# A change to a kernel

A Trainium2 kernel in raw Bass. Each change is traced through the code before it is run; then its result is given, and at the end why.

## The inputs

From the reference program:

~~~python
kernel_name = 'mk_seq_preln_d1_jaxref_r8_515cb0'
~~~

The reference program's inputs, by name, type and shape:

~~~text
L0_attn_x: float32 [8, 512, 256]
L0_attn_Wq: float32 [256, 256]
L0_attn_bq: float32 [256]
L0_attn_Wk: float32 [64, 256]
L0_attn_bk: float32 [64]
L0_attn_Wv: float32 [64, 256]
L0_attn_bv: float32 [64]
L0_attn_Wo: float32 [256, 256]
L0_attn_bo: float32 [256]
L0_ffn_gate_w: float32 [64, 256]
L0_ffn_gu_w: float32 [64, 128, 256]
L0_ffn_dp_w: float32 [64, 256, 64]
L0_ffn_sh_gate_w: float32 [64, 256]
L0_ffn_sh_up_w: float32 [64, 256]
L0_ffn_sh_down_w: float32 [256, 64]
L0_ffn_sh_gate1_w: float32 [1, 256]
~~~

## The kernel

This version passes the check below. Parts that the changes do not touch are left out, as marked.

~~~python
from contextlib import ExitStack
import numpy as np
import concourse.bass as bass
from concourse import mybir
F32 = mybir.dt.float32
F32R = mybir.dt.float32r
BF16 = mybir.dt.bfloat16
I32 = mybir.dt.int32
U32 = mybir.dt.uint32
ALU = mybir.AluOpType
ACT = mybir.ActivationFunctionType
AX = mybir.AxisListType
P = 128
BATCH, SEQ, D = 8, 512, 256
HEADS, KV_HEADS, HEAD_D = 16, 4, 16
KV_D = KV_HEADS * HEAD_D
QK_D = D + KV_D
QKV_D = D + 2 * KV_D
PAIRS_OF_HEADS = HEADS // 2
TILES = SEQ // P
TOKENS = BATCH * SEQ
ALL_TILES = TOKENS // P
KC = D // P
EXPERTS, INNER, TOP = 64, 64, 8
GU = 2 * INNER
SHARED = 2 * INNER + 1
ROUTED = TOKENS * TOP
BLOCKS = ROUTED // P + EXPERTS
ROW = D + 2 * TOP
C_IDX, C_DST = D, D + TOP
EPS = 1e-5
MASKED = -1e30
SKIP = 65536.0
C_IDENT, C_MASK1, C_MASK2, C_TRI, C_PIDX = 0, P, 2 * P, 3 * P, 4 * P
C_COS = 5 * P
C_SIN = C_COS + TILES * 8
C_NSIN = C_SIN + TILES * 8
C_BQKV = C_NSIN + TILES * 8
C_BO = C_BQKV + QKV_D
C_BLK = C_BO + D
C_DSTC = C_BLK + BLOCKS
C_DIGIT = C_DSTC + ALL_TILES * TOP
C_END = C_DIGIT + 4
def held(value):
    return max(value, 0) if isinstance(value, int) else value
def build(nc, x, const, wqkv, wo, wroute, wgu, wdp, wshd, out):
    rows_d = nc.dram_tensor("rows_d", (BLOCKS * P, ROW), F32, kind="Internal").ap()
    res_d = nc.dram_tensor("res_d", (ROUTED, D), F32, kind="Internal").ap()
    x2_d = nc.dram_tensor("x2_d", (TOKENS, D + SHARED), F32, kind="Internal").ap()
    x_v = x.rearrange("b (t p) h -> (b t) p h", p=P)
    x2_v = x2_d.rearrange("(t p) h -> t p h", p=P)
    with ExitStack() as top:
        sem = lambda n: top.enter_context(nc.semaphore(n))
        ksb = lambda n, s, d: top.enter_context(nc.sbuf_tensor(n, s, d))
        cst = ksb("cst", [P, C_END], F32)
        shd_w = ksb("shd_w", [P, D], F32)
        taken = ksb("taken", [EXPERTS, BLOCKS], F32)
        rw_all = ksb("rw_all", [P, ALL_TILES * TOP], F32)
        ident = cst[:, C_IDENT:C_IDENT + P]
        wgu_s = ksb("wgu_s", [P, EXPERTS * KC * GU], F32)
        with nc.sbuf_tensor("wdp_s", [P, EXPERTS * D], F32) as wdp_s:
            pass
        e_w = sem("weights_in")
        e_wdp = sem("down_weights_in")
        e_wdp_zero = sem("down_weights_padded")
        waits_met = sem("waits_met")
        with ExitStack() as ctx:
            sb = lambda n, s, d: ctx.enter_context(nc.sbuf_tensor(n, s, d))
            ps = lambda n, s: ctx.enter_context(nc.psum_tensor(n, s, F32))
# ... lines 70 to 73 left out
            def room(*shape):
                at = taken_up[0]
                taken_up[0] += int(np.prod(shape))
                names = "abcd"[:len(shape)]
                return wgu_s[:, at:taken_up[0]].rearrange(
                    f"p ({' '.join(names)}) -> p {' '.join(names)}", **dict(zip(names[1:], shape[1:])))
# ... lines 80 to 159 left out
            BLANKS = 8
            PIECE = BLOCKS // BLANKS
            def blanks_for(b):
                blocks = (b + 1) * SEQ * TOP // P + EXPERTS - 1
                return min(BLANKS, -(-blocks // PIECE))
            UNIT = 5
            SLOTS = PAIRS_OF_HEADS * UNIT
            PRE_AT, PRE_EVERY, PRE_PARTS = 2, 9, 11
            POST_AT, POST_EVERY, POST_PARTS = 11, 7, 8
            SCATTER_AT = 12
            ROUTE_PARTS = 12
            FIRST_EVERY = 5
            def banks(h, par, t):
                first = isinstance(h, int) and h * 2 + par == 0
                return (ps1 if first and t % 2 else psp), (2 if first and t else 1)
            def ending(h, par, n=2):
                return isinstance(h, int) and h * 2 + par >= BATCH - n
            def x2_at(h, par, t):
                return oT[0][:, t - 2, 0:D + SHARED] if ending(h, par, 1) and t >= 2 else x2[t % 2][:]
            def xr_at(h, par, t):
                return oT[0][:, t, 0:D] if ending(h, par, 1) and t >= 2 else xr[t % 2][:]
            def buffer(h, par, t):
                return t if ending(h, par, 1) else t % 2
            def uses(h, par, t):
                return 1 if ending(h, par, 1) and t >= 2 else (h * 2 + par) * 2 + t // 2 + 1
            def post_bank(h, par, t):
                if ending(h, par, 1):
                    return (psq[:], psp[:, 0], psp[:, 1], ps1[:, 0])[t]
                return psp[:, 0] if ending(h, par) and t % 2 else psq[:]
            def beat(steps, h, par, pre=True, main=True, behind=True, late=True):
                nxt = (h, 1) if par == 0 else (h + 1, 0)
                prv = (h, 0) if par == 1 else (h - 1, 1)
                for slot in range(SLOTS):
                    p, s = divmod(slot, UNIT)
                    ago = [((h, par, p - n) if main else None) if p >= n else
                           ((*prv, PAIRS_OF_HEADS + p - n) if behind else None) for n in (1, 2)]
                    last_route = 29 if main else 22
                    if behind and not pre and 0 <= slot - last_route < ROUTE_PARTS - 1:
                        steps["route"](*prv, slot - last_route)
                    routed = late and not main
                    if routed and slot == 0:
                        steps["route"](h - 1, par, ROUTE_PARTS - 1)
                    if late and not routed and slot < ROUTE_PARTS:
                        steps["route"](h - 1, par, slot)
                    first, spread = (1, 33) if routed else (SCATTER_AT, SLOTS - SCATTER_AT)
                    for n in range(TILES * TOP):
                        if late and slot == first + n * spread // (TILES * TOP):
                            steps["scatter"](h - 1, par, n)
                    for t in reversed(range(TILES)):
                        k = slot - PRE_AT - PRE_EVERY * t
                        if pre and -PRE_AT <= k < PRE_PARTS:
                            steps["pre"](*nxt, t, k)
                    steps["main"]((h, par, p) if main else None, *ago, s)
                    for t in reversed(range(TILES)):
                        k = slot - POST_AT - (POST_EVERY * t if pre else (0, 1, 8, 9)[t] if main else t)
                        if behind and -1 <= k < POST_PARTS:
                            steps["post"](*prv, t, k)
                    steps["products"](*ago, s)
            def route_columns(eng, h, par, k):
                b = h * 2 + par
                c = lambda k, n=1: col[:, k:k + n]
                def chained(ins, step):
                    ins.then_inc(s_pool, 1)
                    eng.wait_ge(s_pool, b * STEPS + step)
                    eng.sem_inc(waits_met)
                STEPS = 12
# ... lines 226 to 247 left out
                if k == 5:
# ... lines 249 to 251 left out
                    eng.tensor_tensor(diag[:], cst[0:EXPERTS, C_IDENT:C_IDENT + EXPERTS].unsqueeze(1)
                                       .to_broadcast([EXPERTS, 3, EXPERTS]),
                                       c(12, 3).unsqueeze(2).to_broadcast([EXPERTS, 3, EXPERTS]),
                                       ALU.mult).then_inc(s_diag, 1)
                    chained(eng.tensor_tensor(c(9), c(8), c(7), ALU.add), 8)
                    chained(eng.tensor_scalar(c(11), c(7), 0.0, c(14), ALU.is_gt, ALU.mult), 9)
# ... lines 258 to 260 left out
                if k == 11:
                    eng.wait_ge(s_slot, b + 1)
                    eng.sem_inc(waits_met)
                    eng.tensor_scalar(slot_i[par][:], slot_f[:], -1.0, None, ALU.add).then_inc(s_sloti, 1)
            def program(eng, steps):
                for name in ("main", "pre", "post", "route", "scatter", "products"):
                    steps.setdefault(name, lambda *a: None)
                for slot in range(-PRE_AT, FIRST_EVERY * (TILES - 1) + PRE_PARTS):
                    for t in range(TILES):
                        if -PRE_AT <= slot - FIRST_EVERY * t < PRE_PARTS:
                            steps["pre"](0, 0, t, slot - FIRST_EVERY * t)
                half = BATCH // 2
                beat(steps, 0, 0, behind=False, late=False)
                beat(steps, 0, 1, late=False)
                beat(steps, 1, 0)
                with eng.Fori(1, half - 1) as h:
                    beat(steps, h, 1)
                    beat(steps, h + 1, 0)
                beat(steps, half - 1, 1, pre=False)
                beat(steps, half, 0, pre=False, main=False)
                beat(steps, half, 1, pre=False, main=False, behind=False)
            block = ctx.enter_context(nc.Block())
            @block.sync
            def _(sp):
                for t in range(TILES):
                    sp.dma_start(xin[:, t, :], x_v[t]).then_inc(s_x[t], 16)
                sp.dma_start(cst[:], const).then_inc(s_const, 16)
                sp.dma_start(wqkv_s[:], wqkv).then_inc(s_const, 16)
                sp.dma_start(wo_s[:], wo).then_inc(s_late, 16)
                sp.dma_start(wroute_s[:], wroute).then_inc(s_late, 16)
                sp.dma_start(shd_w[0:INNER, :], wshd).then_inc(s_late, 16)
                def pre(h, par, t, k):
                    tile = (h * 2 + par) * TILES + t
                    if k == -PRE_AT and not (isinstance(h, int) and h * 2 + par == 0):
                        sp.wait_ge(s_xn, held(tile - TILES + 1))
                        sp.dma_start(xin[:, t, :], x_v[bass.ds(tile, 1)].rearrange("a p h -> p (a h)")
                                     ).then_inc(s_x[t], 16)
                def post(h, par, t, k):
                    tile = (h * 2 + par) * TILES + t
                    if k == 0 and not (ending(h, par) and t >= 2) and not ending(h, par, 1):
                        sp.wait_ge(s_xb, held(tile - 1))
                        sp.dma_start(xr[t % 2][:], x_v[bass.ds(tile, 1)].rearrange("a p h -> p (a h)")
                                     ).then_inc(s_xr[t % 2], 16)
                    if k == 3 and ending(h, par) and not ending(h, par, 1):
                        sp.wait_ge(s_x2, tile + 1)
                        sp.dma_start(xr[t % 2][:], x_v[tile + 2]).then_inc(s_xr[t % 2], 16)
                        if t >= 2:
                            sp.wait_ge(s_o_ps, (BATCH - 1) * TILES)
                            sp.dma_start(xr_at(h, par + 1, t), x_v[tile + TILES]).then_inc(s_xr[t], 16)
                    if k == 7:
                        sp.wait_ge(s_x2, tile + 1)
                        sp.wait_ge(s_pre, tile + 1)
                        sp.dma_start(x2_v[bass.ds(tile, 1)].rearrange("a p h -> p (a h)"), x2_at(h, par, t)
                                     ).then_inc(s_x2out[buffer(h, par, t)], 16)
                program(sp, {"pre": pre, "post": post})
                for t in range(TILES):
                    sp.wait_ge(s_x2out[t], 16 * (2 * BATCH - 1) if t < 2 else 16)
            @block.gpsimd
            def _(pool):
                pool.memset(blank[:, 0:C_IDX], 0.0)
                pool.memset(blank[:, C_IDX:C_DST], -1.0)
                pool.memset(blank[:, C_DST:ROW], 0.0)
                pool.memset(ones_f[:], 1.0)
                pool.memset(minus_half[:], -0.5)
                pool.memset(row0[:], 0.0)
# ... lines 326 to 342 left out
                def pre(h, par, t, k):
                    tile, u = (h * 2 + par) * TILES + t, t % 2
                    if k == 0:
                        pool.wait_ge(s_ln1, tile + 1)
                        pool.sem_inc(waits_met)
                        pool.tensor_scalar(rstd[u][:], mv[u][:, 1:2], EPS, None, ALU.add).then_inc(s_var1, 1)
                        pool.wait_ge(s_var1, tile + 1)
                        pool.tensor_tensor(rstd[u][:], rstd[u][:], minus_half[:], ALU.pow).then_inc(s_rstd1, 1)
# ... lines 351 to 358 left out
                def post(h, par, t, k):
                    tile, u = (h * 2 + par) * TILES + t, t % 2
                    if k == 1 and not ending(h, par):
                        pool.wait_ge(s_xr[u], 16 * uses(h, par, t))
                        pool.wait_ge(s_x2, held(tile - 1))
                        pool.tensor_tensor(xb[u][:], xr[u][:], cst[:, C_BO:C_BO + D], ALU.add).then_inc(s_xb, 1)
                    if k == 2:
                        pool.wait_ge(s_ln2, tile + 1)
                        pool.sem_inc(waits_met)
                        pool.tensor_scalar(rstd2[t][:], mv2[t][:, 1:2], EPS, None, ALU.add).then_inc(s_var2, 1)
                        pool.wait_ge(s_var2, tile + 1)
                        pool.tensor_tensor(rstd2[t][:], rstd2[t][:], minus_half[:], ALU.pow).then_inc(s_rstd2, 1)
                def route(h, par, k):
                    if not ending(h, par, 1):
                        route_columns(pool, h, par, k)
                def scatter(h, par, n):
                    b = h * 2 + par
                    if n == 0:
                        pool.wait_ge(s_sloti, b + 1)
                        pool.wait_ge(s_rw, b + 1)
                        pool.sem_inc(waits_met)
                        for piece in range(blanks_for(b) if isinstance(b, int) else BLANKS):
                            pool.wait_ge(s_blank[piece], 16)
                    t, k = divmod(n, TOP)
                    pool.indirect_dma_start(
                        rows_d, bass.IndirectOffsetOnAxis(ap=slot_i[par][:, t, k:k + 1], axis=0),
                        pay[par][:, t, :], None).then_inc(s_scat[par], 16)
                program(pool, {"pre": pre, "post": post, "route": route, "scatter": scatter})
                for par in range(2):
                    pool.wait_ge(s_scat[par], 16 * TILES * TOP * BATCH // 2)
            @block.tensor
            def _(pe):
                pe.wait_ge(s_const, 32)
                pe.wait_ge(s_memset, 2)
                pe.wait_ge(s_conv, 1)
                def pre(h, par, t, k):
                    tile, u = (h * 2 + par) * TILES + t, t % 2
                    psp, ago = banks(h, par, t)
# ... lines 397 to 422 left out
                def scores(h, par, p, bank, at, i, ab):
                    keys = (i + 1) * P
                    pe.matmul(ps1[:, bank, at:at + keys], qT[par][0:96, p, i * P:(i + 1) * P],
                              kT[par][0:96, 2 * (p // 2) + ab, 0:keys], start=(at == 0), stop=False,
                              skip_group_check=True)
                def masked(ps, bank, mask, first, every):
                    blocks = ps[:, bank, :].rearrange("p (n q) -> p n q", q=P)[:, first::every, :]
                    return pe.matmul(blocks, ident_b[:], mask[:].unsqueeze(1).to_broadcast([P, blocks.shape[1], P]),
                                     start=False, stop=True, skip_group_check=True)
                def pass1(h, par, p, s):
                    U = (h * 2 + par) * PAIRS_OF_HEADS + p
# ... lines 434 to 457 left out
                def max_up(h, par, p, beside):
                    U = (h * 2 + par) * PAIRS_OF_HEADS + p
                    pe.wait_ge(s_msplit, U + 1)
                    if beside:
                        pe.wait_ge(s_red, 5 * U + 6)
                    for i in range(TILES):
                        last = pe.transpose(ps1[:, 0, i * P:(i + 1) * P].bitcast(F32R), mt[p % 2][:, i, :], ident_r[:])
                    last.then_inc(s_m_ps, 1)
                def scoresT(h, par, p, bank, at, kt, ab):
                    n = SEQ - kt * P
                    pe.matmul(ps2[:, bank, at:at + n], kT[par][:, 2 * (p // 2) + ab, kt * P:(kt + 1) * P],
                              qT[par][:, p, kt * P:SEQ], start=(at == 0), stop=False, skip_group_check=True)
                def pass2(h, par, p, s):
                    U = (h * 2 + par) * PAIRS_OF_HEADS + p
# ... lines 472 to 486 left out
                def main(now, one, two, s):
                    if now:
                        pass1(*now, s)
                    if one and s == 1:
                        max_up(*one, now is not None)
                def products(one, two, s):
                    if s < 2 and two:
                        pass2(*two, s + 3)
                    if s >= 2 and one:
                        pass2(*one, s - 2)
                    if s >= 2 and two and two[2] % 2 == 1:
                        for kt in ((0,), (1,), (2, 3))[s - 2]:
                            pv(*two[0:2], two[2] // 2, kt)
# ... lines 500 to 552 left out
                def route(h, par, k):
# ... lines 554 to 562 left out
                    if k == 3:
# ... lines 564 to 567 left out
                        pe.matmul(psq[0:EXPERTS, 1:2], ones_f[0:EXPERTS, 0:EXPERTS], col[:, 7:8],
                                  start=True, stop=True).then_inc(s_base_ps, 1)
                    if k == 7:
                        pe.wait_ge(s_diag, b + 1)
# ... lines 572 to 575 left out
                            pe.matmul(at, ones_f[0:EXPERTS, :], diag[:, 0, :], start=True, stop=False)
                            for t0 in range(t):
                                pe.matmul(at, ones_b[:], chosen[:, t0, :], start=False, stop=False)
                            last = pe.matmul(at, tri_b[:], chosen[:, t, :], start=False, stop=True)
                        last.then_inc(s_rank_ps, 1)
                program(pe, {"pre": pre, "main": main, "products": products, "post": post, "route": route})
            @block.scalar
            def _(act):
                act.wait_ge(s_memset, 1)
                blanks = rows_d.rearrange("(n j p) r -> n p j r", p=P, j=PIECE)
                act.wait_ge(s_memset, 2)
                def pre(h, par, t, k):
                    b = h * 2 + par
                    tile, u = b * TILES + t, t % 2
# ... lines 590 to 606 left out
                    if k in (9, 10):
                        if t == 0 and k == 9:
                            act.wait_ge(s_s2, held(40 * (b - 1)))
                        rows = 96 if k == 9 else P
                        for half in range(2):
# ... lines 612 to 620 left out
                def exps(h, par, p, s):
                    b = h * 2 + par
                    U = b * PAIRS_OF_HEADS + p
                    if s == 0 and p % 2 == 0:
                        act.wait_ge(s_pv, held(b * KV_HEADS + p // 2 - 1))
                    act.wait_ge(s_s2, 5 * U + s + 1)
                    act.activation(pexp[p % 4][:, s, :], ps2[:, (5 * p + s) % 2, :], ACT.Exp,
                                   scale=HEAD_D ** -0.5).then_inc(s_exp, 1)
                def main(now, one, two, s):
                    if now and isinstance(now[0], int):
                        n, off = divmod(3 * ((now[0] * 2 + now[1]) * SLOTS + now[2] * UNIT + s), SLOTS)
                        if n < BLANKS and off < 3:
                            act.dma_start(blanks[n], blank[:].unsqueeze(1).to_broadcast([P, PIECE, ROW])
                                          ).then_inc(s_blank[n], 16)
                    if s == 1 and one:
                        h, par, p = one
                        act.wait_ge(s_m_ps, (h * 2 + par) * PAIRS_OF_HEADS + p + 1)
                        act.copy(qT[par][96:128, p, :], ps1[96:128, 0, :].bitcast(F32R)).then_inc(s_m, 1)
                    if s == 0 and two and two[2] in (2, 4, 6):
                        take_o(*two[0:2], two[2] // 2 - 1)
                def products(one, two, s):
                    if s < 2 and two:
                        exps(*two, s + 3)
                    if s >= 2 and one:
                        exps(*one, s - 2)
                def take_o(h, par, g):
                    b = h * 2 + par
                    act.wait_ge(s_pv, b * KV_HEADS + g + 1)
                    act.wait_ge(s_o_ps, held(TILES * (b - 1)))
                    act.copy(oT[par][:, g, :], psv[:]).then_inc(s_oT, 1)
                def post(h, par, t, k):
# ... lines 652 to 655 left out
                    if t >= 2 and 0 <= k < 6 and isinstance(h, int) and h * 2 + par == BATCH - 1:
                        act.wait_ge(s_pv, BATCH * KV_HEADS)
                        act.wait_ge(s_s2, BATCH * SLOTS)
                        part, width = (t - 2) * 6 + k, EXPERTS * KC * GU // (2 * TILES)
                        cut = slice(part * width, (part + 1) * width)
                        if part < 2 * TILES:
                            act.dma_start(wgu_s[:, cut], wgu[:, cut]).then_inc(e_w, 16)
                        else:
                            cut = slice((part - 2 * TILES) * EXPERTS * D // TILES,
                                       (part - 2 * TILES + 1) * EXPERTS * D // TILES)
                            act.dma_start(wdp_s[0:INNER, cut], wdp[:, cut]).then_inc(e_wdp, 16)
                    if k == 1:
                        act.wait_ge(s_yT_ps, tile + 1)
# ... lines 669 to 672 left out
                    if k == 6:
                        act.wait_ge(s_pre_ps, tile + 1)
                        act.copy(logit[par][:, t, :], at[:, 0:EXPERTS])
                        act.wait_ge(s_x2out[buffer(h, par, t)], held(16 * (uses(h, par, t) - 1)))
                        act.copy(x2_at(h, par, t)[:, D:D + SHARED], at[:, EXPERTS:EXPERTS + SHARED]).then_inc(s_pre, 1)
                def route(h, par, k):
                    b = h * 2 + par
                    if k == 1:
                        act.wait_ge(s_shift, b + 1)
                        act.activation(etop[:], etop[:], ACT.Exp).then_inc(s_etop, 1)
                    if k == 8:
                        act.wait_ge(s_rank_ps, b + 1)
                        act.copy(thd[:], psq[:, 384:512].rearrange("p (a e) -> p a e", a=2)).then_inc(s_thd, 1)
                program(act, {"pre": pre, "main": main, "products": products, "post": post, "route": route})
            @block.vector
            def _(dve):
                dve.wait_ge(s_const, 32)
                dve.memset(shd_w[INNER:P, :], 0.0)
                dve.tensor_copy(ident_r[:], ident)
                dve.tensor_copy(ident_b[:], ident)
                dve.tensor_copy(mask1[:], cst[:, C_MASK1:C_MASK1 + P])
                dve.tensor_copy(mask2[:], cst[:, C_MASK2:C_MASK2 + P])
                dve.tensor_copy(tri_b[:], cst[:, C_TRI:C_TRI + P]).then_inc(s_conv, 1)
                dve.wait_ge(s_memset, 2)
                def pre(h, par, t, k):
# ... lines 698 to 705 left out
                    if k == 1:
# ... lines 707 to 709 left out
                        dve.tensor_scalar(xn[u][:], xin[:, t, :], mv[u][:, 0:1], rstd[u][:], ALU.subtract,
                                          ALU.mult).then_inc(s_xn, 1)
                    if k == 3:
                        dve.wait_ge(s_qkv_ps, tile + 1)
# ... lines 714 to 742 left out
                    def largest(tile, bank, at, n, heads):
                        src = ps1[:, bank, at:at + n]
                        if len(heads) == 2:
                            src = src.rearrange("p (a n) -> p a n", a=2)
                        return dve.tensor_reduce(nmax[u][:, tile, heads[0]:heads[-1] + 1], src, AX.X, ALU.max,
                                                 negate=True)
# ... lines 749 to 808 left out
                def route(h, par, k):
# ... lines 810 to 828 left out
                    if k == 8:
                        dve.wait_ge(s_pool, 12 * b + 8)
                        blk = cst[0:EXPERTS, C_BLK:C_BLK + BLOCKS]
                        dve.scalar_tensor_tensor(out=taken[:], in0=blk, scalar=col[:, 8:9], in1=taken[:],
                                                 op0=ALU.is_ge, op1=ALU.subtract).then_inc(s_tk, 1)
                        dve.wait_ge(s_tk, 4 * b + 2)
                        dve.scalar_tensor_tensor(out=taken[:], in0=blk, scalar=col[:, 9:10], in1=taken[:],
                                                 op0=ALU.is_ge, op1=ALU.subtract).then_inc(s_tk, 2)
                    if k == 9:
                        dve.wait_ge(s_thd, b + 1)
                        rank = psq[:, 0:TILES * EXPERTS].rearrange("p (t e) -> p t e", e=EXPERTS)
                        wide = lambda a: thd[:, a, :].unsqueeze(1).to_broadcast([P, TILES, EXPERTS])
                        dve.tensor_tensor(place[:], rank, wide(0), ALU.is_ge).then_inc(s_pl, 1)
                        dve.wait_ge(s_pl, 4 * b + 1)
                        dve.tensor_tensor(place[:], place[:], wide(1), ALU.mult).then_inc(s_pl, 1)
                        dve.wait_ge(s_pl, 4 * b + 2)
                        dve.tensor_tensor(place[:], rank, place[:], ALU.add).then_inc(s_pl, 1)
                        dve.wait_ge(s_pl, 4 * b + 3)
                        dve.tensor_tensor(place[:], place[:], chosen[:], ALU.mult).then_inc(s_pl, 1)
                    if k == 10:
                        dve.wait_ge(s_pl, 4 * b + 4)
                        dve.sem_inc(waits_met)
                        for t in range(TILES):
                            last = dve.max(slot_f[:, t, :], place[:, t, :])
                        last.then_inc(s_slot, 1)
                    if k == 11 and ending(h, par, 1):
                            dve.wait_ge(s_s2, BATCH * SLOTS)
                            dve.memset(wdp_s[INNER:P, :], 0.0).then_inc(e_wdp_zero, 1)
                program(dve, {"pre": pre, "main": main, "post": post, "route": route})
        with ExitStack() as ctx:
            sb = lambda n, s, d: ctx.enter_context(nc.sbuf_tensor(n, s, d))
            ps = lambda n, s: ctx.enter_context(nc.psum_tensor(n, s, F32))
            held_back = sb("held_back", [P, EXPERTS * D], F32)
            PAIRS = BLOCKS // 2
            G, R, Y, A = 16, 4, 10, 3
            GATE, TURN, DOWN = 2, 4, 6
            owner = sb("owner", [P, BLOCKS], F32)
            offs = sb("offs", [1, BLOCKS], I32)
            pidx_neg = sb("pidx_neg", [EXPERTS, P], F32)
            xg = sb("xg", [P, G, ROW], F32)
            xT = sb("xT", [P, A, 2, KC, P], F32)
            inner = sb("inner", [P, A, 2, P], F32)
            innerT = sb("innerT", [P, A, 2, P], F32)
            y = sb("y", [P, Y, D], F32)
            hit = sb("hit", [P, G // R, R, TOP], F32)
# ... lines 874 to 881 left out
            acc = sb("acc", [P, 2, D], F32)
            fin = sb("fin", [P, 2, D], F32)
            psA = ps("psA", [P, 2, SEQ])
            psB = ps("psB", [P, 2, SEQ])
            psD = ps("psD", [P, 2, SEQ])
            psC = ps("psC", [P, 2, SEQ])
            (e_zero, e_neg, e_own_ps, e_own, e_offs, e_a_ps, e_a, e_b_ps, e_sg, e_in, e_c_ps, e_c, e_d_ps, e_d,
             e_hit, e_hits, e_pick, e_dst, c_half, c_gate, c_sh, c_t_ps, c_t, c_y_ps, c_mix) = [sem(n) for n in (
                 "zeros pidx_negated owner_psum owner_ready offsets_ready xgT_psum xgT_ready gu_psum silu_ready "
                 "inner_ready innerT_psum innerT_ready down_psum yrow_ready hit_ready hits_ready picked_ready "
                 "dst_ready shared_tanh shared_gate sh_ready shT_psum shT_ready shared_psum shared_added").split()]
            e_x = [sem(f"xg_in{k}") for k in range(G // 2)]
            e_out = [sem(f"y_out{k}") for k in range(Y)]
            c_in = [sem(f"yk_in{k}") for k in range(2)]
            c_out = [sem(f"fin_out{k}") for k in range(2)]
# ... lines 897 to 900 left out
            STEPS = PAIRS + DOWN + 1
            LOADED_BEFORE, SUMMED_AFTER = 26, 12
            SUM_STEPS, TURN_SHARED, DOWN_SHARED, MIX = 4, 2, 4, 5
            def complete(tile):
                return min(BLOCKS, (tile // TILES + 1) * SEQ * TOP // P + EXPERTS - 1)
            def every(tile):
                return 6 if tile // TILES == BATCH - 2 else 8
            def load_turn(tile):
                return complete(tile) + LOADED_BEFORE + every(tile) * (tile % TILES)
            def sum_step(tile):
                return (complete(tile) + every(tile) * (tile % TILES)) // 2 + SUMMED_AFTER
            late_sums = [tile for tile in range(ALL_TILES) if sum_step(tile) + MIX >= STEPS]
            def tile_at(step):
                return [(tile, step - sum_step(tile)) for tile in range(ALL_TILES)
                        if tile not in late_sums and 0 <= step - sum_step(tile) <= MIX]
            shared_bank = [(sum_step(tile) if tile not in late_sums else tile) % 2 for tile in range(ALL_TILES)]
            block = ctx.enter_context(nc.Block())
            @block.sync
            def _(sp):
                def load_tile(tile):
                    for n in range(Y):
                        written = (complete(tile) - n + Y - 1) // Y
                        sp.wait_ge(e_out[n], 16 * written)
                    if tile >= 2:
                        sp.wait_ge(c_acc[tile % 2], TOP * (tile // 2))
                        sp.wait_ge(c_sh, tile - 1)
                    sp.dma_start(yk[:, tile % 2].rearrange("p k h -> p (k h)"), res_v[tile]).then_inc(c_in[tile % 2], 16)
                    sp.dma_start(xs[:, tile % 2], x2_v[tile]).then_inc(c_in[tile % 2], 16)
                tile = 0
                for i in range(PAIRS):
                    j = 2 * i
                    if j >= G:
                        sp.wait_ge(e_a_ps, i - G // 2 + 1)
                        sp.wait_ge(e_pick, (j - G) // R + 1)
                    sp.dma_start(xg[:, j % G:j % G + 2, :], rows_v[i]).then_inc(e_x[i % (G // 2)], 16)
                    while tile < ALL_TILES and load_turn(tile) <= j + 1:
                        load_tile(tile)
                        tile += 1
                while tile < ALL_TILES:
                    load_tile(tile)
                    tile += 1
            @block.vector
            def _(dve):
                dve.tensor_scalar(pidx_neg[:], cst[0:EXPERTS, C_PIDX:C_PIDX + P], -1.0, None,
                                  ALU.mult).then_inc(e_neg, 1)
                dve.wait_ge(e_own_ps, 1)
                dve.tensor_copy(owner[:], psA[:, 0, 0:BLOCKS]).then_inc(e_own, 1)
                dve.wait_ge(e_own, 1)
                dve.tensor_scalar(offs[:], owner[0:1, :], float(D), None, ALU.mult).then_inc(e_offs, 1)
                def pick(q):
                    m, k = q % (G // R), q * R % G
                    for r in range(0, R, 2):
                        dve.wait_ge(e_x[(k + r) // 2], 16 * (q * R // G + 1))
                    own = owner[:, q * R:q * R + R].unsqueeze(2).to_broadcast([P, R, TOP])
                    dve.tensor_tensor(hit[:, m], xg[:, k:k + R, C_IDX:C_IDX + TOP], own,
                                      ALU.is_equal).then_inc(e_hit, 1)
                    dve.wait_ge(e_hit, q + 1)
                    dve.tensor_tensor(hit[:, m], xg[:, k:k + R, C_DST:C_DST + TOP], hit[:, m],
                                      ALU.mult).then_inc(e_hits, 1)
                    dve.wait_ge(e_hits, q + 1)
                    dve.tensor_reduce(picked[:, m], hit[:, m], AX.X, ALU.add).then_inc(e_pick, 1)
                def destine(q):
                    k = q * R % (2 * G)
                    dve.wait_ge(e_pick, q + 1)
                    if q * R >= 2 * G:
                        for r in range(R):
                            j = q * R + r - 2 * G
                            dve.wait_ge(e_out[j % Y], 16 * (j // Y + 1))
                    dve.tensor_scalar(dst_i[:, k:k + R], picked[:, q % (G // R)], SKIP, None,
                                      ALU.add).then_inc(e_dst, 1)
                def gated(i):
                    dve.wait_ge(e_sg, i + 1)
                    a = i % A
                    up = psB[:, i % 2, 0:2 * GU].rearrange("p (b u i) -> p b u i", b=2, u=2)[:, :, 1, :]
                    dve.tensor_tensor(inner[:, a, :, 0:INNER], inner[:, a, :, 0:INNER], up, ALU.mult).then_inc(e_in, 1)
                def shared(tile):
                    u = tile % 2
                    dve.wait_ge(c_half, tile + 1)
                    dve.tensor_scalar(half_t[:, u], half_t[:, u], 0.5, 0.5, ALU.mult, ALU.add).then_inc(c_gate, 1)
                    dve.wait_ge(c_gate, tile + 1)
                    if tile >= 2:
                        dve.wait_ge(c_t_ps, tile - 1)
                    dve.scalar_tensor_tensor(out=sh[:, u, 0:INNER], in0=act_s[:, u], scalar=half_t[:, u],
                                             in1=xs[:, u, D + INNER + 1:D + SHARED],
                                             op0=ALU.mult, op1=ALU.mult).then_inc(c_sh, 1)
                def add(tile, k):
                    u = tile % 2
                    if k == 0:
                        dve.wait_ge(c_in[u], 32 * (tile // 2 + 1))
                    else:
                        dve.wait_ge(c_acc[u], TOP * (tile // 2) + k)
                    at = tile * TOP + k
                    dve.scalar_tensor_tensor(out=acc[:, u], in0=yk[:, u, k], scalar=rw_all[:, at:at + 1],
                                             in1=xs[:, u, 0:D] if k == 0 else acc[:, u],
                                             op0=ALU.mult, op1=ALU.add).then_inc(c_acc[u], 1)
                def mix(tile):
                    u = tile % 2
                    dve.wait_ge(c_acc[u], TOP * (tile // 2 + 1))
                    dve.wait_ge(c_y_ps, tile + 1)
                    step = STEPS if tile in late_sums else sum_step(tile) + DOWN_SHARED
                    dve.wait_ge(e_c, min(PAIRS, step - TURN + 1))
                    if tile >= 2:
                        dve.wait_ge(c_out[u], 16 * (tile // 2))
                    dve.tensor_tensor(fin[:, u], psC[:, shared_bank[tile], 2 * P:2 * P + D], acc[:, u],
                                      ALU.add).then_inc(c_mix, 1)
# ... lines 1006 to 1023 left out
                    shared(tile)
                    for k in range(TOP):
                        add(tile, k)
                    mix(tile)
            @block.scalar
            def _(act):
                act.wait_ge(e_zero, 2)
                def xT_copy(i):
                    act.wait_ge(e_a_ps, i + 1)
                    if i >= A:
                        act.wait_ge(e_b_ps, i - A + 1)
                    act.copy(xT[:, i % A], psA[:, i % 2, :].rearrange("p (b k n) -> p b k n", b=2, k=KC)).then_inc(e_a, 1)
                def silu(i):
                    act.wait_ge(e_b_ps, i + 1)
                    if i >= A:
                        act.wait_ge(e_c_ps, i - A + 1)
                    gate = psB[:, i % 2, 0:2 * GU].rearrange("p (b u i) -> p b u i", b=2, u=2)[:, :, 0, :]
                    act.activation(inner[:, i % A, :, 0:INNER], gate, ACT.Silu).then_inc(e_sg, 1)
                def innerT_copy(i):
                    act.wait_ge(e_c_ps, i + 1)
                    if i >= A:
                        act.wait_ge(e_d_ps, i - A + 1)
                    act.copy(innerT[:, i % A].rearrange("p b n -> p (b n)"), psC[:, i % 2, 0:2 * P]).then_inc(e_c, 1)
                def y_copy(i):
                    act.wait_ge(e_d_ps, i + 1)
                    for j in (2 * i, 2 * i + 1):
                        if j >= Y:
                            act.wait_ge(e_out[j % Y], 16 * (j // Y))
                    act.copy(y[:, 2 * i % Y:2 * i % Y + 2, :].rearrange("p b h -> p (b h)"), psD[:, i % 2, :]).then_inc(e_d, 1)
                def shared(tile):
                    u = tile % 2
                    act.wait_ge(c_in[u], 32 * (tile // 2 + 1))
                    if tile >= 2:
                        act.wait_ge(c_sh, tile - 1)
                    act.activation(act_s[:, u], xs[:, u, D:D + INNER], ACT.Silu)
                    act.activation(half_t[:, u], xs[:, u, D + INNER:D + INNER + 1], ACT.Tanh, scale=0.5).then_inc(c_half, 1)
                def shT_copy(tile):
                    u = tile % 2
                    act.wait_ge(c_t_ps, tile + 1)
                    if tile >= 2:
                        act.wait_ge(c_y_ps, tile - 1)
                    act.copy(shT[:, u], psC[:, shared_bank[tile], 2 * P:3 * P]).then_inc(c_t, 1)
                def store(tile):
                    act.wait_ge(c_mix, tile + 1)
                    act.dma_start(out_v[tile], fin[:, tile % 2, :]).then_inc(c_out[tile % 2], 16)
# ... lines 1069 to 1094 left out
                    store(stored)
                    stored += 1
                for k in range(2):
                    act.wait_ge(c_out[k], 16 * ALL_TILES // 2)
            @block.tensor
            def _(pe):
                pe.wait_ge(e_neg, 1)
                pe.matmul(psA[:, 0, 0:BLOCKS], pidx_neg[:], taken[:], start=True, stop=True).then_inc(e_own_ps, 1)
                pe.wait_ge(e_offs, 1)
                pe.wait_ge(e_w, 16 * 2 * TILES)
                pe.wait_ge(e_wdp, 16 * TILES)
                pe.wait_ge(e_wdp_zero, 1)
                offsets = {}
                def load_offsets(j):
                    _, values = nc.values_load_multi_w_load_instructions(
                        offs[0:1, j:j + 4], engines=(mybir.EngineType.PE,), min_val=0, max_val=(EXPERTS - 1) * D,
                        skip_runtime_bounds_check_because="an owner counts the experts that end before a block, at most 63")
                    for r in range(4):
                        offsets[j + r] = values[r]
                def turn_x(i):
                    pe.wait_ge(e_x[i % (G // 2)], 16 * (2 * i // G + 1))
                    for b in range(2):
                        for c in range(KC):
                            last = pe.transpose(psA[:, i % 2, (b * KC + c) * P:(b * KC + c + 1) * P],
                                                xg[:, (2 * i + b) % G, c * P:(c + 1) * P], ident)
                    last.then_inc(e_a_ps, 1)
                def gate_up(i):
                    pe.wait_ge(e_a, i + 1)
                    for b in range(2):
                        off = offsets[2 * i + b]
                        for c in range(KC):
                            last = pe.matmul(psB[:, i % 2, b * GU:(b + 1) * GU], xT[:, i % A, b, c, :],
                                             wgu_s[:, bass.ds(off + c * GU, GU)], start=(c == 0), stop=(c == KC - 1))
                    last.then_inc(e_b_ps, 1)
                def turn_inner(i):
                    pe.wait_ge(e_in, i + 1)
                    for b in range(2):
                        last = pe.transpose(psC[:, i % 2, b * P:(b + 1) * P], inner[:, i % A, b, :], ident)
                    last.then_inc(e_c_ps, 1)
                def down(i):
                    if i >= 2:
                        pe.wait_ge(e_d, i - 1)
                    pe.wait_ge(e_c, i + 1)
                    for b in range(2):
                        off = offsets[2 * i + b]
                        last = pe.matmul(psD[:, i % 2, b * D:(b + 1) * D], innerT[:, i % A, b, :],
                                         wdp_s[:, bass.ds(off, D)], start=True, stop=True)
                    last.then_inc(e_d_ps, 1)
                def turn_shared(tile):
                    pe.wait_ge(c_sh, tile + 1)
                    pe.transpose(psC[:, shared_bank[tile], 2 * P:3 * P], sh[:, tile % 2, :], ident).then_inc(c_t_ps, 1)
                def down_shared(tile):
                    pe.wait_ge(c_t, tile + 1)
                    pe.matmul(psC[:, shared_bank[tile], 2 * P:2 * P + D], shT[:, tile % 2, :], shd_w[:],
                              start=True, stop=True).then_inc(c_y_ps, 1)
# ... lines 1150 to 1171 left out
                for tile in late_sums:
                    pe.wait_ge(c_mix, tile if tile == late_sums[0] else tile - 1)
                    turn_shared(tile)
                    down_shared(tile)
            @block.gpsimd
            def _(pool):
                pool.memset(sh[:], 0.0).then_inc(e_zero, 1)
                pool.memset(inner[:], 0.0).then_inc(e_zero, 1)
                for j in range(BLOCKS):
                    if j % R == 0:
                        pool.wait_ge(e_dst, j // R + 1)
                    if j % 2 == 0:
                        pool.wait_ge(e_d, j // 2 + 1)
                    pool.indirect_dma_start(
                        res_d, bass.IndirectOffsetOnAxis(ap=dst_i[:, j % (2 * G):j % (2 * G) + 1], axis=0), y[:, j % Y, :], None,
                        bounds_check=ROUTED - 1, oob_is_err=False).then_inc(e_out[j % Y], 16)
                for n in range(Y):
                    pool.wait_ge(e_out[n], 16 * ((BLOCKS - n + Y - 1) // Y))
def constants():
    c = np.zeros((P, C_END), np.float32)
# ... lines 1192 to 1207 left out
def kernel(**inputs):
# ... lines 1209 to 1211 left out
    def rows(w):
        return np.ascontiguousarray(w.T.reshape(KC, P, -1).transpose(1, 0, 2))
# ... lines 1214 to 1230 left out
    for name, v in arrays.items():
        arrays[name] = np.ascontiguousarray(v)
        args.append(nc.dram_tensor(name, v.shape, mybir.dt.from_np(v.dtype), kind="ExternalInput").ap())
    args.append(nc.dram_tensor("out_d", (BATCH, SEQ, D), F32, kind="ExternalOutput").ap())
# ... lines 1235 to 1238 left out
~~~

## The check

Each version is built for the chip and then run in the instruction-level simulator with its race detector on. The run must end, and the outputs must be finite and agree with the reference within bounds. A version can fail by a data race, a semaphore race, a deadlock, NaN or inf, wrong values, a read of memory that it has not written, or a refusal by the build. The simulator fills memory that was never written with NaN and refuses most reads of bytes that still belong to an earlier tile. The race detector takes semaphore waits and drains, with what follows from them, as order. Queue order serves between TensorE's matmuls and transposes, except in the row-tile case below; on another engine it does not order a compute instruction's write after an earlier compute instruction's read, whatever the distance. It also counts as data races, when nothing orders them, two engines on one PSUM bank and 32-partition quadrant, reads included; two matmuls from different row tiles of one tiling mode into one bank and quadrant; and two Pool instructions in which different Q7 cores both read or both write the same 16 partitions, the cores being counted from each operand's start partition. A wait on an engine's compute instruction covers its earlier compute instructions. Most reads of SBUF or PSUM bytes last written under another tensor's name are refused, padding included.

## Change 1, to the kernel above

~~~diff
--- before.py
+++ after.py
@@ -56,6 +56,9 @@
         shd_w = ksb("shd_w", [P, D], F32)
         taken = ksb("taken", [EXPERTS, BLOCKS], F32)
         rw_all = ksb("rw_all", [P, ALL_TILES * TOP], F32)
+        pidx_neg = cst[0:EXPERTS, C_PIDX:C_PIDX + P]
+        owner = cst[:, C_BLK:C_BLK + BLOCKS]
+        offs = taken[0:1, :].bitcast(I32)
         ident = cst[:, C_IDENT:C_IDENT + P]
         wgu_s = ksb("wgu_s", [P, EXPERTS * KC * GU], F32)
         with nc.sbuf_tensor("wdp_s", [P, EXPERTS * D], F32) as wdp_s:
@@ -279,9 +282,7 @@
                 beat(steps, half - 1, 1, pre=False)
                 beat(steps, half, 0, pre=False, main=False)
                 beat(steps, half, 1, pre=False, main=False, behind=False)
-            block = ctx.enter_context(nc.Block())
-            @block.sync
-            def _(sp):
+            def attention_sp(sp):
                 for t in range(TILES):
                     sp.dma_start(xin[:, t, :], x_v[t]).then_inc(s_x[t], 16)
                 sp.dma_start(cst[:], const).then_inc(s_const, 16)
@@ -315,8 +316,7 @@
                 program(sp, {"pre": pre, "post": post})
                 for t in range(TILES):
                     sp.wait_ge(s_x2out[t], 16 * (2 * BATCH - 1) if t < 2 else 16)
-            @block.gpsimd
-            def _(pool):
+            def attention_pool(pool):
                 pool.memset(blank[:, 0:C_IDX], 0.0)
                 pool.memset(blank[:, C_IDX:C_DST], -1.0)
                 pool.memset(blank[:, C_DST:ROW], 0.0)
@@ -386,8 +386,7 @@
                 program(pool, {"pre": pre, "post": post, "route": route, "scatter": scatter})
                 for par in range(2):
                     pool.wait_ge(s_scat[par], 16 * TILES * TOP * BATCH // 2)
-            @block.tensor
-            def _(pe):
+            def attention_pe(pe):
                 pe.wait_ge(s_const, 32)
                 pe.wait_ge(s_memset, 2)
                 pe.wait_ge(s_conv, 1)
@@ -579,8 +578,7 @@
                             last = pe.matmul(at, tri_b[:], chosen[:, t, :], start=False, stop=True)
                         last.then_inc(s_rank_ps, 1)
                 program(pe, {"pre": pre, "main": main, "products": products, "post": post, "route": route})
-            @block.scalar
-            def _(act):
+            def attention_act(act):
                 act.wait_ge(s_memset, 1)
                 blanks = rows_d.rearrange("(n j p) r -> n p j r", p=P, j=PIECE)
                 act.wait_ge(s_memset, 2)
@@ -684,10 +682,10 @@
                         act.wait_ge(s_rank_ps, b + 1)
                         act.copy(thd[:], psq[:, 384:512].rearrange("p (a e) -> p a e", a=2)).then_inc(s_thd, 1)
                 program(act, {"pre": pre, "main": main, "products": products, "post": post, "route": route})
-            @block.vector
-            def _(dve):
+            def attention_dve(dve):
                 dve.wait_ge(s_const, 32)
                 dve.memset(shd_w[INNER:P, :], 0.0)
+                dve.tensor_scalar(pidx_neg, pidx_neg, -1.0, None, ALU.mult)
                 dve.tensor_copy(ident_r[:], ident)
                 dve.tensor_copy(ident_b[:], ident)
                 dve.tensor_copy(mask1[:], cst[:, C_MASK1:C_MASK1 + P])
@@ -851,9 +849,6 @@
                         for t in range(TILES):
                             last = dve.max(slot_f[:, t, :], place[:, t, :])
                         last.then_inc(s_slot, 1)
-                    if k == 11 and ending(h, par, 1):
-                            dve.wait_ge(s_s2, BATCH * SLOTS)
-                            dve.memset(wdp_s[INNER:P, :], 0.0).then_inc(e_wdp_zero, 1)
                 program(dve, {"pre": pre, "main": main, "post": post, "route": route})
         with ExitStack() as ctx:
             sb = lambda n, s, d: ctx.enter_context(nc.sbuf_tensor(n, s, d))
@@ -862,9 +857,6 @@
             PAIRS = BLOCKS // 2
             G, R, Y, A = 16, 4, 10, 3
             GATE, TURN, DOWN = 2, 4, 6
-            owner = sb("owner", [P, BLOCKS], F32)
-            offs = sb("offs", [1, BLOCKS], I32)
-            pidx_neg = sb("pidx_neg", [EXPERTS, P], F32)
             xg = sb("xg", [P, G, ROW], F32)
             xT = sb("xT", [P, A, 2, KC, P], F32)
             inner = sb("inner", [P, A, 2, P], F32)
@@ -885,9 +877,9 @@
             psB = ps("psB", [P, 2, SEQ])
             psD = ps("psD", [P, 2, SEQ])
             psC = ps("psC", [P, 2, SEQ])
-            (e_zero, e_neg, e_own_ps, e_own, e_offs, e_a_ps, e_a, e_b_ps, e_sg, e_in, e_c_ps, e_c, e_d_ps, e_d,
+            (e_zero, e_own_ps, e_own, e_offs, e_a_ps, e_a, e_b_ps, e_sg, e_in, e_c_ps, e_c, e_d_ps, e_d,
              e_hit, e_hits, e_pick, e_dst, c_half, c_gate, c_sh, c_t_ps, c_t, c_y_ps, c_mix) = [sem(n) for n in (
-                 "zeros pidx_negated owner_psum owner_ready offsets_ready xgT_psum xgT_ready gu_psum silu_ready "
+                 "zeros owner_psum owner_ready offsets_ready xgT_psum xgT_ready gu_psum silu_ready "
                  "inner_ready innerT_psum innerT_ready down_psum yrow_ready hit_ready hits_ready picked_ready "
                  "dst_ready shared_tanh shared_gate sh_ready shT_psum shT_ready shared_psum shared_added").split()]
             e_x = [sem(f"xg_in{k}") for k in range(G // 2)]
@@ -917,6 +909,7 @@
             block = ctx.enter_context(nc.Block())
             @block.sync
             def _(sp):
+                attention_sp(sp)
                 def load_tile(tile):
                     for n in range(Y):
                         written = (complete(tile) - n + Y - 1) // Y
@@ -926,6 +919,8 @@
                         sp.wait_ge(c_sh, tile - 1)
                     sp.dma_start(yk[:, tile % 2].rearrange("p k h -> p (k h)"), res_v[tile]).then_inc(c_in[tile % 2], 16)
                     sp.dma_start(xs[:, tile % 2], x2_v[tile]).then_inc(c_in[tile % 2], 16)
+                for par in range(2):
+                    sp.wait_ge(s_scat[par], 16 * TILES * TOP * BATCH // 2)
                 tile = 0
                 for i in range(PAIRS):
                     j = 2 * i
@@ -941,12 +936,13 @@
                     tile += 1
             @block.vector
             def _(dve):
-                dve.tensor_scalar(pidx_neg[:], cst[0:EXPERTS, C_PIDX:C_PIDX + P], -1.0, None,
-                                  ALU.mult).then_inc(e_neg, 1)
+                attention_dve(dve)
                 dve.wait_ge(e_own_ps, 1)
-                dve.tensor_copy(owner[:], psA[:, 0, 0:BLOCKS]).then_inc(e_own, 1)
+                dve.tensor_copy(owner, psA[:, 0, 0:BLOCKS]).then_inc(e_own, 1)
                 dve.wait_ge(e_own, 1)
-                dve.tensor_scalar(offs[:], owner[0:1, :], float(D), None, ALU.mult).then_inc(e_offs, 1)
+                dve.tensor_scalar(offs, owner[0:1, :], float(D), None, ALU.mult).then_inc(e_offs, 1)
+                dve.wait_ge(s_s2, BATCH * SLOTS)
+                dve.memset(wdp_s[INNER:P, :], 0.0).then_inc(e_wdp_zero, 1)
                 def pick(q):
                     m, k = q % (G // R), q * R % G
                     for r in range(0, R, 2):
@@ -1027,6 +1023,7 @@
                     mix(tile)
             @block.scalar
             def _(act):
+                attention_act(act)
                 act.wait_ge(e_zero, 2)
                 def xT_copy(i):
                     act.wait_ge(e_a_ps, i + 1)
@@ -1098,8 +1095,10 @@
                     act.wait_ge(c_out[k], 16 * ALL_TILES // 2)
             @block.tensor
             def _(pe):
-                pe.wait_ge(e_neg, 1)
-                pe.matmul(psA[:, 0, 0:BLOCKS], pidx_neg[:], taken[:], start=True, stop=True).then_inc(e_own_ps, 1)
+                attention_pe(pe)
+                pe.wait_ge(s_thd, BATCH)
+                pe.wait_ge(s_tk, 4 * BATCH)
+                pe.matmul(psA[:, 0, 0:BLOCKS], pidx_neg, taken[:], start=True, stop=True).then_inc(e_own_ps, 1)
                 pe.wait_ge(e_offs, 1)
                 pe.wait_ge(e_w, 16 * 2 * TILES)
                 pe.wait_ge(e_wdp, 16 * TILES)
@@ -1175,6 +1174,9 @@
                     down_shared(tile)
             @block.gpsimd
             def _(pool):
+                attention_pool(pool)
+                for t in range(TILES):
+                    pool.wait_ge(s_x2out[t], 16 * (2 * BATCH - 1) if t < 2 else 16)
                 pool.memset(sh[:], 0.0).then_inc(e_zero, 1)
                 pool.memset(inner[:], 0.0).then_inc(e_zero, 1)
                 for j in range(BLOCKS):
~~~

### Trace

1. Hunks in order.
 - Top: `pidx_neg`, `owner` become views of `cst`; `offs` becomes an I32 view of `taken` row 0.
 - Five attention bodies become functions; the first `nc.Block()` goes.
 - DVE setup gains an in-place negation of the C_PIDX columns.
 - The `wdp_s[INNER:P]` memset leaves route k == 11.
 - Three expert SBUF tensors and semaphore `e_neg` go.
 - SP calls attention, then waits on both `s_scat` before the `xg` loads.
 - DVE calls attention, then owner, offs, and the `wdp_s` memset.
 - ACT calls attention. PE calls attention, then waits `s_thd` 8 and `s_tk` 32 before the owner matmul.
 - Pool calls attention, waits on `s_x2out[0..3]`, then memsets `sh` and `inner`.

2. The block boundary ordered every engine. It is gone, while the expert tensors take addresses that the closed attention stack gave back. So each first expert write needs its own order after attention's last accesses. Builds now also happen inside later closures, so Python names bound again could matter.

3. Names. Attention functions look up names of `build` when called, after the expert assignments. Names that the expert part binds include `G, R, Y, A, STEPS, xT, y, hit, acc, psA`, `block`. `route_columns` sets its own `STEPS = 12`; `masked` takes `ps` and `every` as parameters; `tile` is assigned locally in each helper. `SLOTS`, `UNIT`, `PIECE`, `BLANKS`, `held` are not rebound. The printed attention lines use none of the expert tensors. The attention allocations and parts of pre and post are left out, so a clash on `xT`, for instance, cannot be checked.

4. `pidx_neg`. DVE waits `s_const` 32, which is both loads, then negates columns 512..639 on partitions 0..63. Input and output are the same elements in one instruction. The later copy incs `s_conv`; PE waits `s_conv` 1 at its start, and a wait covers earlier instructions of that engine. The matmul reads negated values, once. The bytes stay under the name `cst`. Another use of C_PIDX would be on left-out lines; none is printed.

5. `taken`, last batch b = 7. `s_tk` needs 4 per batch: printed incs are 1 and 2 at k == 8, preceded by one that the wait `4 * b + 2` implies. The end value is 32 and PE waits 32. The matmul has K = 64, M = 128, N = 320: 1280 bytes, within one bank. It writes all 128 partitions, so the full-height `owner` copy reads written PSUM.

6. Can `owner` overwrite C_BLK while it is still read? The readers printed are the two DVE operations at k == 8. The last incs `s_tk` to 32, PE waits on that, and DVE waits `e_own_ps` 1 before the copy. That chain orders the write. The conversion to `offs` waits `e_own` 1, and its overwrite of `taken` row 0 comes after the matmul read, through `e_own_ps`. Output is int32 with values at most 63*256; bitcast keeps 4 bytes and the name `taken`. PE's register loads wait `e_offs`.

7. PSUM. Does the owner matmul hit a bank in use? It writes `psA` bank 0 of the expert layout. ACT's last attention read of PSUM is the `thd` copy; `s_thd` 8 covers it and earlier ones. DVE reads `psq` again at k == 9, in `place`, after `s_tk` 32. The two waits do not cover that read of rank. A conflict exists only if `psq` sits at the first bank. With `psp`, `ps1` and `ps2` indexed by two banks and `psq`, `psv` single, five names fill eight banks, but their order is on left-out lines. All other expert PE writes follow `e_offs`, which DVE gives after k == 9 and k == 10, so only this one write has the question. It remains open on printed lines.

8. SP's first `xg` load. It follows `s_scat[0]` and `s_scat[1]` at 16*4*8*4 = 2048 each: four batches per parity, 32 scatters each, all counted. The last batch's scatters follow `s_sloti` 8 and `s_rw` 8. The slot conversion follows `s_slot`, which follows place, which follows `s_thd` 8, which follows `s_rank_ps` 8 from PE. So PE, ACT and DVE attention work before these incs is covered. `x2` output reads are waited for on SP in `attention_sp`, at 240, 240, 16, 16. `rows_d` is complete, blanks included, since Pool waits `s_blank` before scattering. `x2_d` reads later on SP follow its own waits.

9. Pool's memsets of `sh` and `inner` might fall on live `x2` or `pay` bytes. Pool waits the scatters itself, inside `attention_pool`, and now `s_x2out`; the chain of step 8 covers the compute engines. Two engines waiting on one semaphore without clearing it is no semaphore race.

10. ACT writes `xT` only after `e_zero` 2, so after Pool's waits. DVE's first expert SBUF writes into new space are `hit` and `picked`, after `e_x`, hence after SP's scatter waits. `y`, `innerT`, `acc` and `fin` depend on these in turn. `dst_i` follows `e_pick`.

11. `wdp_s` memset. Its old place was DVE's k == 11 of the last batch, after `s_s2` 320. Now it comes a few DVE instructions later with the same wait. `held_back` still covers the 65536 bytes, so expert tensors do not overlap them. Partitions 64..127 differ from the ACT load's 0..63. PE still waits `e_wdp_zero` 1.

12. Deadlock. DVE waits `e_own_ps`, PE waits ACT's `s_thd` and DVE's k == 8; both precede. PE then waits `e_w` 128 and `e_wdp` 64, from ACT DMAs in attention. Pool's `s_x2out` waits need SP and ACT attention work only. ACT waits for Pool, which needs slots from DVE, already issued. No cycle. `e_neg` is gone with both its wait and its inc.

13. Other carried data. `shd_w` rows 64..127 are zeroed before `s_conv`; rows 0..63 ride on `s_late`, whose PE wait is left out. `rw_all` reads follow `s_rw` through scatter, SP and `e_x`. Space falls by three tensors and a semaphore.

14. Weighing. Printed lines close the SBUF reuse. The riskiest new access is the owner matmul into `psA` bank 0, closed by `s_thd` for ACT and, for DVE's later rank read, only if `psq` is elsewhere. Name clashes in left-out lines are the second doubt. The forecast is a pass, with a data race as the main alternative.

Verdict before the run: it passes the check (chance of passing: 69 in 100).

### Result

The version passed the check. It also gave the right result on a Trainium2 chip.

## Why change 1 passed

A near version failed with a data race:

~~~text
RaceCondition: Single-core race (core 0)
WRITE(inner) without proper synchronization with prior op READ(oT0) that updates x2_out2 to 16, but this WRITE only waited on x2_out2 >= 0. The prior op is SDMA packets on HWDGE queue of SP (qSPDynamicHW) engines 0,1,2,3,4,5,6,7,8,9,10,11,12,13,14,15 (#99 on engine 0).
Prior Instruction I-382 :  SP DMACopy wait:S[preact_ready]>=31 out=[dt.float32@x2_d_set+1478400:[[385, 128], [1, 385]]] in=[dt.float32@oT0_set:[[2048, 128], [1, 385]]] queue=qSPDynamicHW mode=Copy oob_is_err=True cce_op=AluOpType.bypass single_packet=False ant_dge_precooked=True  update:S[x2_out2]+=16
[cut]
~~~

From that version to this one:

~~~diff
--- before.py
+++ after.py
@@ -1176,4 +1176,6 @@
             def _(pool):
                 attention_pool(pool)
+                for t in range(TILES):
+                    pool.wait_ge(s_x2out[t], 16 * (2 * BATCH - 1) if t < 2 else 16)
                 pool.memset(sh[:], 0.0).then_inc(e_zero, 1)
                 pool.memset(inner[:], 0.0).then_inc(e_zero, 1)
~~~

The change removes the first `nc.Block()`, so the expert tensors reuse attention's SBUF addresses with no boundary between the two phases. Each first expert write needs its own order after attention's last accesses.

The easiest place to break is Pool's `pool.memset(inner[:], 0.0)`. The last batch's tiles 2 and 3 are stored from `oT[0]` through `x2_at`, by an SP DMA that incs `s_x2out[t]`. At its end `attention_pool` waits only for `s_scat`, and a scatter implies nothing about that DMA having read its source.

The added lines `for t in range(TILES):` / `pool.wait_ge(s_x2out[t], 16 * (2 * BATCH - 1) if t < 2 else 16)` wait for all four semaphores: 240, 240, 16, 16.

The near version lacks exactly these two lines. Its message names WRITE(inner) against READ(oT0), "updates x2_out2 to 16, but this WRITE only waited on x2_out2 >= 0". SP's own wait at the end of `attention_sp` orders SP, not Pool.

The deciding rule comes from the message and the check: only a semaphore wait that reaches the writing engine orders its compute write after an SP DMA's read. The DMA page agrees that the full increment is the completion signal.

The trace in hindsight. The forecast was right. Steps 8 and 9 decided it: the scatter waits cover the compute engines and Pool "now `s_x2out`" covers the stores. Step 9 guessed at "live `x2` or `pay` bytes"; the near run names `oT0` under `inner`. Step 5 counts `s_tk` rightly: one inc on left-out lines, then 1 and 2 at k == 8, which gives 4 per batch. Step 12 is false in "need SP and ACT attention work only": the stores wait for `s_pre`, and ACT gives it only after its wait on `s_pre_ps`, which stands for PE work. That is still attention work, which waits for nothing of the expert phase, so the conclusion of no cycle stands. The pass settles step 7's doubt about `psq` and the owner matmul for the checker, and the name clashes of step 3. Steps 3, 4, 7 and 13 rested partly on left-out lines.

To carry over. When a block boundary is removed and later tensors reuse earlier addresses, check that each engine's first write waits, on that engine or through a chain, for every DMA that still reads those bytes, and not only for the compute engines.
